# A change to a kernel

A Trainium2 kernel in raw Bass. Each change is traced through the code before it is run; then its result is given, and at the end why.

## The inputs

From the reference program:

~~~python
kernel_name = 'mk_macaron_d1_jaxref_r4_1d248c'
_drawn_inputs = setup_inputs
def setup_inputs(seed: int=0):
    np.random.seed(seed)
    _w = jnp.asarray
    def _L0_attn_setup():
        import jax, jax.numpy as jnp
        import numpy as np
        import math
        B, S, D = (4, 512, 256)
        H = 16
        HD = D // H
        DL = 64
        LAMBDA_DECAY = 0.01
        key = jax.random.key(seed)
        ks = jax.random.split(key, 8)
        sc = lambda fan_in: 1.0 / math.sqrt(fan_in)
        return {'x': jax.random.normal(ks[0], (B, S, D), dtype=jnp.float32), 'W_q': jax.random.normal(ks[1], (D, D), dtype=jnp.float32) * sc(D), 'W_k': jax.random.normal(ks[2], (D, D), dtype=jnp.float32) * sc(D), 'W_v': jax.random.normal(ks[3], (D, D), dtype=jnp.float32) * sc(D), 'W_o': jax.random.normal(ks[4], (D, D), dtype=jnp.float32) * sc(D), 'W_down_kv': jax.random.normal(ks[5], (D, DL), dtype=jnp.float32) * sc(D), 'W_up_k': jax.random.normal(ks[6], (DL, D), dtype=jnp.float32) * sc(DL), 'W_up_v': jax.random.normal(ks[7], (DL, D), dtype=jnp.float32) * sc(DL)}
    _L0_attn_in = _L0_attn_setup()
    def _L0_ffn_setup():
        import jax, jax.numpy as jnp
        import numpy as np
        EMBED = 256
        NUM_EXPERTS = 8
        TOP_K = 2
        key = jax.random.key(seed)
        ks = jax.random.split(key, 6)
        scale = EMBED ** (-0.5)
        return {'x': jax.random.normal(ks[0], (4, 1024, EMBED), jnp.float32), 'router_w': jax.random.normal(ks[1], (EMBED, NUM_EXPERTS), jnp.float32) * scale, 'router_b': jnp.zeros((NUM_EXPERTS,), jnp.float32), 'we_gate': jax.random.normal(ks[2], (NUM_EXPERTS, EMBED, EMBED), jnp.float32) * scale, 'we_up': jax.random.normal(ks[3], (NUM_EXPERTS, EMBED, EMBED), jnp.float32) * scale, 'we_down': jax.random.normal(ks[4], (NUM_EXPERTS, EMBED, EMBED), jnp.float32) * scale}
    _L0_ffn_in = _L0_ffn_setup()
    _d = {'L0_attn_x': _L0_attn_in['x'], 'L0_attn_W_q': _L0_attn_in['W_q'], 'L0_attn_W_k': _L0_attn_in['W_k'], 'L0_attn_W_v': _L0_attn_in['W_v'], 'L0_attn_W_o': _L0_attn_in['W_o'], 'L0_attn_W_down_kv': _L0_attn_in['W_down_kv'], 'L0_attn_W_up_k': _L0_attn_in['W_up_k'], 'L0_attn_W_up_v': _L0_attn_in['W_up_v'], 'L0_ffn_router_w': _L0_ffn_in['router_w'], 'L0_ffn_router_b': _L0_ffn_in['router_b'], 'L0_ffn_we_gate': _L0_ffn_in['we_gate'], 'L0_ffn_we_up': _L0_ffn_in['we_up'], 'L0_ffn_we_down': _L0_ffn_in['we_down']}
    _x0 = _d['L0_attn_x']
    _d['L0_attn_x'] = jax.random.normal(jax.random.fold_in(jax.random.key(seed), 1), (16, 1024, 256), dtype=_x0.dtype)
    del _x0
    return _d
def setup_inputs(seed=0):
    import zlib
    import numpy as np
    out = dict(_drawn_inputs(seed))
    spreads = {'L0_ffn_router_b': (0.0, 0.1)}
    factors = {}
    for name, (base, spread) in spreads.items():
        noise = np.random.default_rng([zlib.crc32(name.encode()), seed]).standard_normal(out[name].shape)
        drawn = base * np.exp(spread * noise) if base else spread * noise
        out[name] = jnp.asarray(drawn.astype(out[name].dtype))
    for name, factor in factors.items():
        out[name] = (out[name] * factor).astype(out[name].dtype)
    return out
~~~

## The kernel

This version passes the check below. Parts that the changes do not touch are left out, as marked.

~~~python
import concourse.bass as bass
from concourse import mybir
from contextlib import ExitStack
import numpy as np
F32 = mybir.dt.float32
BF16 = mybir.dt.bfloat16
F32R = mybir.dt.float32r
I32 = mybir.dt.int32
U32 = mybir.dt.uint32
ACT = mybir.ActivationFunctionType
ALU = mybir.AluOpType
AX = mybir.AxisListType
D = 256
S = 1024
# ... lines 15 to 18 left out
B = 16
# ... lines 20 to 26 left out
        self.engine, self.met = engine, {}
    def wait_ge(self, sem, n):
        if n > self.met.get(id(sem), 0):
            self.met[id(sem)] = n
            self.engine.wait_ge(sem, n)
class Signal:
    def __init__(self, sem, base):
        self.sem, self.base = sem, base
    def at(self, n):
        return self.sem, (self.base + n if n > 0 else 0)
class Signals:
    def __init__(self, nc, ctx):
        self.nc, self.ctx, self.sems, self.value = nc, ctx, {}, {}
    def new(self, name, total):
        if name not in self.sems:
            self.sems[name] = self.ctx.enter_context(self.nc.semaphore(name))
            self.value[name] = 0
        s = Signal(self.sems[name], self.value[name])
        self.value[name] += total
        return s
    def ring(self, name, totals):
        return [self.new(f"{name}{i}", n) for i, n in enumerate(totals)]
    def ends(self):
        return [(self.sems[k], v) for k, v in self.value.items()]
class Steps:
    def __init__(self, sem):
        self.sem, self.n = sem, 0
    def end(self, instruction):
        instruction.then_inc(self.sem, 1)
        self.n += 1
        return self.sem, self.n
def fence(w, ends):
    for sem, n in ends:
# ... lines 60 to 62 left out
class Moe:
    XB, Z, NX, NYB, CBF = 8, 4, 8, 6, 3
    def __init__(self, nc, sig, NT, xin, out, xs, ys, cst, w, begin, tag, tables=None, cuts=()):
# ... lines 66 to 76 left out
        NG, NB, Z, XB, NX, NYB, CBF = self.NG, self.NB, self.Z, self.XB, self.NX, self.NYB, self.CBF
        ctx = ExitStack()
        def sb(name, shape, dt=F32):
            return ctx.enter_context(nc.sbuf_tensor(tag + name, shape, dt))
# ... lines 81 to 84 left out
        self.ident = sb("ident", [128, 128])
# ... lines 86 to 91 left out
        self.P, self.EX, self.M = sb("P", [128, NT, 2]), sb("EX", [128, NT, 2]), sb("M", [128, NT, 2])
        self.X = sb("X", [128, XB, 4, D])
        self.xT = sb("xT", [128, Z, 2, 512])
        self.st, self.mv = sb("st", [128, Z, 4, 6]), sb("mv", [128, Z, 4, 2])
        self.ve, self.sq, self.rs = sb("ve", [128, Z, 4]), sb("sq", [128, Z, 4]), sb("rs", [128, Z, 4])
# ... lines 97 to 122 left out
        self.x_in = sig.ring("m_x_in", [16 * n for n in shares_of(NG, XB)])
# ... lines 124 to 129 left out
        self.var, self.root, self.normed = (sig.new("m_" + n, NG) for n in ("var", "root", "normed"))
# ... lines 131 to 135 left out
        self.rows, self.gate_diff, self.gate_exp, self.gates = (
            sig.new("m_" + n, 1) for n in ("rows", "gate_diff", "gate_exp", "gates"))
# ... lines 138 to 165 left out
    def sync(self, e, w):
        XB, NG, NX, NYB, NB = self.XB, self.NG, self.NX, self.NYB, self.NB
        fence(w, self.begin)
        for dst, src in ((self.ident[:], self.cst["ident"]), (self.trif[:], self.cst["tri"]),
                         (self.misc[:], self.cst["misc"]), (self.jf[:], self.cst["jf"]),
                         (self.rw[:], self.wt["rw"].rearrange("(k p) n -> p k n", p=128)),
                         (self.rb[:], self.wt["rb"].rearrange("(o n) -> o n", o=1).to_broadcast([128, E]))):
# ... lines 173 to 229 left out
        if not self.tables:
            late = range(self.cuts[-2], NG)
            for q in range(len(late) + 2):
                combine(late, q)
    def tensor(self, e, w, bank):
        NG, NB, Z = self.NG, self.NB, self.Z
# ... lines 236 to 309 left out
    def scalar(self, e, w, bank):
        NG, NB, Z = self.NG, self.NB, self.Z
# ... lines 312 to 347 left out
    def vector(self, e, w, bank, own):
# ... lines 349 to 359 left out
        for g in range(NG + 4):
# ... lines 361 to 404 left out
            if 0 <= (i := g - 1) < NG:
                z, xb = i % Z, i % self.XB
                sq, rs, ve = self.sq[:, z, :], self.rs[:, z, :], self.ve[:, z, :]
# ... lines 408 to 479 left out
        def add(groups, q):
# ... lines 481 to 513 left out
        if not self.tables:
            late = range(self.cuts[-2], NG)
            for q in range(len(late) + 2):
                add(late, q)
    def split_weight(self, e, w, i):
        dst = self.shares[i][1]
        w.wait_ge(*self.w_hi.at(i + 1))
        e.tensor_tensor(dst[1], self.wst[:, i % 2], dst[0].bitcast(F32), ALU.subtract).then_inc(self.w_lo.sem, 1)
    def results(self, e, w, own):
        P, T1, G = self.P, self.T1, self.G
        for x in range(E):
            for p in range(self.NH):
                tt = slice(4 * self.cuts[p], 4 * self.cuts[p + 1])
# ... lines 527 to 539 left out
    def gpsimd(self, e, w):
        NG = self.NG
        fence(w, self.begin)
        for g in range(NG):
            xb = g % self.XB
            w.wait_ge(*self.placed.at(g + 1))
            for t in range(4):
                for k in range(2):
                    e.indirect_dma_start(self.xs, bass.IndirectOffsetOnAxis(ap=self.idx[:, xb, t, k:k + 1], axis=0),
                                         self.X[:, xb, t, :], None).then_inc(self.scattered[xb].sem, 16)
        def gather(groups, q, blocks):
            for g in self.stage(groups, q)[0]:
                z = g % self.CBF
                for i in range(self.NYB):
                    w.wait_ge(*self.y_out[i].at(16 * shares_of(blocks, self.NYB)[i]))
                w.wait_ge(*self.rows.at(1))
                w.wait_ge(*self.added.at(g - self.CBF + 1))
                for t in range(4):
                    for k in range(2):
                        e.indirect_dma_start(
                            self.Y[:, z, 2 * t + k, :], None, self.ys[0:128 * blocks, :],
                            bass.IndirectOffsetOnAxis(ap=self.yi[:, 4 * g + t, k:k + 1], axis=0)).then_inc(self.y_in[z].sem, 16)
        if not self.tables:
            for j in range(self.NB + 2):
                if (q := self.early_at(j)) is not None:
                    gather(range(self.cuts[1]), q, self.NB0)
            for q in self.early_rest():
                gather(range(self.cuts[1]), q, self.NB0)
            late = range(self.cuts[-2], NG)
# ... lines 569 to 575 stand in the diff
        self.parts, self.mdram, self.cst, self.w, self.begin = parts, mdram, cst, w, begin
        self.NPAIR = NPAIR = B * H // 2
        NS, NP = self.NS, self.NP
        ctx = ExitStack()
        def sb(name, shape, dt=F32):
            return ctx.enter_context(nc.sbuf_tensor("at_" + name, shape, dt))
        self.qst, self.kst = sb("qst", [128, NS, 2, S], F32R), sb("kst", [128, NS, 2, S], F32R)
        self.P, self.Sd = sb("P", [128, NP, 512]), sb("Sd", [128, 4, 8, 128])
# ... lines 584 to 590 stand in the diff
        self.res, self.ob = sb("res", [128, 2, 512]), sb("ob", [128, 2, 512])
        self.ident, self.Dm = sb("ident", [128, 128]), sb("Dm", [128, 128])
        self.decay = sb("decay", [128, 2, S])
        self.wq, self.wk, self.wo = sb("wq", [128, 2, D]), sb("wk", [128, 2, D]), sb("wo", [128, 2, D])
        self.wd, self.wuk, self.wuv = sb("wd", [128, 2, DL]), sb("wuk", [DL, D]), sb("wuv", [DL, D])
# ... lines 596 to 598 left out
        self.st, self.mv = sb("st", [128, 6]), sb("mv", [128, 8, 2])
        self.ve, self.sq, self.rs = sb("ve", [128, 8]), sb("sq", [128, 8]), sb("rs", [128, 8])
        self.mx, self.mab = sb("mx", [128, 2, 2, 56]), sb("mab", [128, 2, 16])
        self.m = sb("m", [128, 2, 16])
        self.mT, self.mp = sb("mT", [16, 2, 128]), sb("mp", [16, 2, 2, 128], F32R)
        self.yib, self.gab = sb("yib", [128, 8, 2], U32), sb("gab", [128, 8, 2])
        self.rows = self.xT[:].rearrange("p k (t d) -> p (k t) d", d=D)
        ctx.close()
        self.plan = list(self.order())
# ... lines 608 to 614 stand in the diff
        self.ones_set, self.v_ones, self.v_zero = (sig.new("a_" + n, 1) for n in ("ones_set", "v_ones", "v_zero"))
        self.w_ready = sig.new("a_w_ready", 2)
        self.added, self.var, self.root, self.normed = (sig.new("a_" + n, B * k) for n, k in (("added", 2), ("var", 1), ("root", 1), ("normed", 1)))
        self.scaled, self.q_hi, self.q_lo = (sig.new("a_" + n, 8 * B) for n in ("scaled", "q_hi", "q_lo"))
        self.filled, self.taken = sig.new("a_filled", len(self.unit)), sig.new("a_taken", len(self.unit))
        self.s_filled, self.s_read = sig.new("a_s_filled", 16 * NPAIR), sig.new("a_s_read", 16 * NPAIR)
# ... lines 621 to 633 stand in the diff
                    return
                yield item
# ... lines 636 to 670 stand in the diff
        if b == 0:
            yield ("load", 0)
        for half in range(2):
            yield ("gather", b, half)
            yield from [None] * 10
# ... lines 676 to 702 left out
    def norm_order(self, p):
# ... lines 704 to 709 left out
        for ch in range(2):
            for k in range(2):
                yield from (None, ("oturn", b, ch, k))
            for t2 in range(2 * ch, 2 * ch + 2):
                yield from (None, ("out", b, t2), None, ("sum", b, t2))
                if t2 < 2:
                    yield ("res", b, t2 + 2)
    def number(self):
        self.unit = {}
        for item in self.plan:
# ... lines 720 to 727 stand in the diff
        return self.taken.at(self.unit[item] + 1)
# ... lines 729 to 735 stand in the diff
        runs = [(0, o, 128 * o + 128, 896 - 128 * o, 1), (896 - 128 * o, o + 1, 0, 128 * o + 128, 0)]
        out = []
        for col, t, key, n, side in runs:
            for c0 in (0, 512):
# ... lines 740 to 743 left out
    def turned_pieces(self, kb, qh):
        out = []
        for q0, n, side in ((0, 128 * kb, 0), (128 * kb + 128, 896 - 128 * kb, 1)):
            a, z = max(q0, 512 * qh), min(q0 + n, 512 * qh + 512)
            if z > a:
                out.append((a, z - a, side))
        return out
    def sync(self, e, w):
        NS, wt, cst = self.NS, self.w, self.cst
        fence(w, self.begin)
        def fold(a):
            return a.rearrange("(k p) n -> p k n", p=128)
        for dst, src in ((self.ident[:], cst["ident"]), (self.decay[:, 0], cst["decn"]), (self.decay[:, 1], cst["decp"]),
# ... lines 757 to 759 left out
            e.dma_start(dst, src).then_inc(self.loaded.sem, 16)
        for kind, *at in self.plan:
            if kind == "load":
                b = at[0]
                if b:
                    w.wait_ge(*self.full("turn", b - 1, 1, 1))
                    w.wait_ge(*self.added.at(2 * b))
                e.dma_start(self.XR[:], self.x0[b].rearrange("(t p) d -> p t d", p=128)).then_inc(self.x_in.sem, 16)
                e.dma_start(self.yib[:], self.tables[0][:, 8 * b:8 * b + 8, :]).then_inc(self.x_in.sem, 16)
                e.dma_start(self.gab[:], self.tables[1][:, 8 * b:8 * b + 8, :]).then_inc(self.x_in.sem, 16)
            if kind == "keep":
                b = at[0]
                w.wait_ge(*self.added.at(2 * b + 2))
                e.dma_start(self.x1[b].rearrange("(t p) d -> p t d", p=128), self.XR[:]).then_inc(self.x1_out.sem, 16)
            if kind == "send":
                b, i = at
                of, hf, ch = i // 4, i // 2 % 2, i % 2
                if b >= 2:
                    for s in range(NS):
                        w.wait_ge(*self.stacked[s].at(192 * len(range(s, 8 * (b - 1), NS))))
# ... lines 780 to 791 stand in the diff
                    for tile, of, part in ((self.kst, 1, (0, 1, 0)), (self.qst, 0, (0, 0, 1))):
                        for r, c in enumerate(part):
                            row = 64 * hh + 16 * r
                            e.dma_start(tile[row:row + 16, s].bitcast(F32), self.parts[b % 2, of, c, h]).then_inc(self.stacked[s].sem, 16)
            if kind == "msend":
# ... lines 797 to 799 left out
                e.dma_start(self.mdram[z], self.mp[:, z].bitcast(F32)).then_inc(self.m_out.sem, 16)
                w.wait_ge(*self.m_out.at(16 * (p + 1)))
                for hh in (1, 0):
                    for v in range(2):
                        e.dma_start(self.qst[64 * hh + 48:64 * hh + 50, s, v, :].bitcast(F32).rearrange("c (t q) -> c t q", q=128),
                                    self.mdram[z, 8 * hh:8 * hh + 8].rearrange("t c q -> c t q")).then_inc(self.m_rows[s].sem, 16)
            if kind == "res":
                b, t2 = at
                w.wait_ge(*self.x1_out.at(16 * (b + 1)))
# ... lines 809 to 816 left out
    def tensor(self, e, w, ps, bank):
        NS, NP, V = self.NS, self.NP, bank[7]
# ... lines 819 to 821 left out
        def scores(n, o, z):
            s, r = n // 2 % NS, 64 * (n % 2)
            w.wait_ge(*self.stacked[s].at(192 * (n // 2 // NS + 1)))
            w.wait_ge(*self.s_read.at(z - 1))
            ins = None
            for col, t, key, ln, side in self.score_pieces(o):
                if ins:
                    yield
                ins = e.matmul(ps[:, 1024 * (z % 2) + col:1024 * (z % 2) + col + ln], self.qst[r:r + 48, s, side, 128 * t:128 * t + 128],
# ... lines 831 to 848 stand in the diff
            if item in self.unit:
                a = self.unit[item]
                to = bank[4 + a % 3]
                w.wait_ge(*self.taken.at(a - 2))
            if kind == "weight" and at[0] < 2:
# ... lines 854 to 856 left out
                ins.then_inc(self.filled.sem, 1)
            if kind == "weight" and at[0] == 2:
# ... lines 859 to 863 left out
                ins.then_inc(self.filled.sem, 1)
            if kind == "turn":
                b, ch, k = at
                w.wait_ge(*self.normed.at(b + 1))
# ... lines 868 to 900 left out
            if kind == "norm":
# ... lines 902 to 905 left out
                ins.then_inc(self.filled.sem, 1)
            if kind == "oturn":
                b, ch, k = at
                w.wait_ge(*self.shared.at(8 * b + 8))
                for t in range(4):
                    ins = e.transpose(to[:, 128 * t:128 * t + 128], self.OT[:, 4 * ch + t, 128 * k:128 * k + 128], self.ident[:])
                ins.then_inc(self.filled.sem, 1)
            if kind == "out":
                b, t2 = at
                w.wait_ge(*self.result("oturn", b, t2 // 2, 1))
                for j in range(2):
                    t = 2 * (t2 % 2) + j
                    for k in range(2):
                        ins = e.matmul(to[:, D * j:D * j + D], self.OF[:, k, 128 * t:128 * t + 128], self.wo[:, k, :],
                                       start=(k == 0), stop=(k == 1))
# ... lines 921 to 936 stand in the diff
                w.wait_ge(*self.result("values", b, 3))
                w.wait_ge(*self.v_ones.at(1))
# ... lines 939 to 945 stand in the diff
                                 start=(kb == 0), stop=(kb == 7)).then_inc(self.weighed.sem, 1)
    def scalar(self, e, w, bank):
        NP = self.NP
        fence(w, self.begin)
        for item in self.plan:
            kind, *at = item
            if item in self.unit:
                a = self.unit[item]
                of = bank[4 + a % 3]
                w.wait_ge(*self.filled.at(a + 1))
            if kind == "weight" and at[0] < 2:
                e.activation(self.wT.rearrange("p (j i q) -> p j i q", j=2, i=2)[:, :, at[0], :],
                             of[:, 0:256].rearrange("p (j q) -> p j q", j=2), ACT.Copy).then_inc(self.taken.sem, 1)
            if kind == "weight" and at[0] == 2:
                e.activation(self.wkv[:], of[:, 0:128].rearrange("p (k n) -> p k n", k=2), ACT.Copy).then_inc(self.taken.sem, 1)
            if kind == "root":
                b = at[0]
                w.wait_ge(*self.var.at(b + 1))
                e.activation(self.sq[:], self.ve[:], ACT.Sqrt).then_inc(self.root.sem, 1)
            if kind == "turn":
                b, ch, k = at
                w.wait_ge(*self.added.at(2 * b + 2))
                if b:
                    w.wait_ge(*self.full("values", b - 1, 3))
                e.activation(self.xT[:, k, 512 * ch:512 * ch + 512], of, ACT.Copy).then_inc(self.taken.sem, 1)
            if kind == "latent":
                b, ch = at
                e.activation(self.lat[:, 512 * ch:512 * ch + 512], of[0:DL, :], ACT.Copy).then_inc(self.taken.sem, 1)
            if kind == "project":
                b, i = at
                w.wait_ge(*self.scaled.at(8 * b + i))
                e.activation(self.qr[:], of, ACT.Copy).then_inc(self.taken.sem, 1)
# ... lines 978 to 985 stand in the diff
                    w.wait_ge(*self.weighed.at(256 * (b - 1)))
                e.activation(self.V[:, b % 2, 2 * t2:2 * t2 + 2, :, 0:16], of.rearrange("p (t h d) -> p t h d", t=2, h=H), ACT.Copy).then_inc(self.taken.sem, 1)
            if kind == "mturn":
                p = at[0]
                w.wait_ge(*self.m_out.at(16 * (p - 1)))
                e.activation(self.mp[:, p % 2, 0, :], of[0:16, 0:128], ACT.Copy, scale=-1.0)
                e.activation(self.mT[:, p % 2, :], of[0:16, 0:128], ACT.Copy, scale=-1.0).then_inc(self.taken.sem, 1)
            if kind == "norm":
                p = at[0]
                w.wait_ge(*self.shared.at(p - 1))
                e.activation(self.On[:, p % 2], of, ACT.Copy).then_inc(self.taken.sem, 1)
            if kind == "oturn":
                b, ch, k = at
                if ch or b:
                    w.wait_ge(*self.full("out", b if ch else b - 1, 1 if ch else 3))
                e.activation(self.OF[:, k, :], of, ACT.Copy).then_inc(self.taken.sem, 1)
            if kind == "out":
                b, t2 = at
# ... lines 1004 to 1014 stand in the diff
                w.wait_ge(*(self.full("norm", p - 2) if p >= 2 else self.result("weight", 2)))
                e.activation(self.Ou[:, p % 2], bank[7], ACT.Copy).then_inc(self.ou_copied.sem, 1)
    def vector(self, e, w, ps, bank, own):
        XR, sq, rs, ve, mv = self.XR, self.sq, self.rs, self.ve, self.mv
        fence(w, self.begin)
        for r in (32, 96):
            ins = e.memset(self.kst[r:r + 32, :, :, :].bitcast(F32), 1.0)
        ins.then_inc(self.ones_set.sem, 1)
        e.memset(self.V[:, :, :, :, 16:17], 1.0).then_inc(self.v_ones.sem, 1)
        e.memset(bank[7], 0.0).then_inc(self.v_zero.sem, 1)
        w.wait_ge(*self.loaded.at(176))
        e.tensor_tensor(self.wk[:], self.wk[:], self.wv, ALU.add).then_inc(self.w_ready.sem, 1)
# ... lines 1027 to 1045 stand in the diff
                if t:
                    w.wait_ge(*last)
                k = own.end(e.bn_stats(self.st[:], XR[:, t, :]))
                w.wait_ge(*k)
                last = own.end(e.bn_aggr(mv[:, t, :], self.st[:]))
            if kind == "var":
                w.wait_ge(*last)
                e.tensor_scalar_add(ve[:], mv[:, :, 1], EPS).then_inc(self.var.sem, 1)
            if kind == "newton":
                b = at[0]
                w.wait_ge(*self.root.at(b + 1))
                k = own.end(e.reciprocal(rs[:], sq[:]))
                w.wait_ge(*k)
                k = own.end(e.tensor_tensor(sq[:], rs[:], rs[:], ALU.mult))
                w.wait_ge(*k)
                k = own.end(e.tensor_tensor(sq[:], sq[:], ve[:], ALU.mult))
# ... lines 1062 to 1093 stand in the diff
                w.wait_ge(*last_fold)
                k = own.end(e.tensor_reduce(self.mab[:, 0, :], self.mx[:, p % 2].rearrange("p h (t k) -> p (h t) k", k=7), op=ALU.max, axis=AX.X))
                w.wait_ge(*k)
                w.wait_ge(*self.shifted.at(2 * (p - 1)))
                if p >= 2:
                    w.wait_ge(*self.full("mturn", p - 2))
# ... lines 1100 to 1118 stand in the diff
        for kind, *at in self.plan:
            if kind == "gather":
                b, half = at
                w.wait_ge(*self.x_in.at(48 * (b + 1)))
                w.wait_ge(*self.added.at(2 * b + half))
                if b:
                    w.wait_ge(*self.full("values", b - 1, 3))
                for t in range(4):
# ... lines 1127 to 1132 stand in the diff
                w.wait_ge(*self.result("project", b, i))
                w.wait_ge(*self.q_lo.at(8 * b + i))
                e.tensor_tensor(qs[:], self.qr[:].rearrange("p (o t) -> p o t", o=1).to_broadcast([128, 2, 512]),
                                self.decay[:, :, 512 * ch:512 * ch + 512], ALU.mult).then_inc(self.scaled.sem, 1)
# ... lines 1137 to 1143 stand in the diff
                w.wait_ge(*self.m_max.at(p + 1))
                sd = self.Sd[:, n % 4]
                e.tensor_tensor(sd, sd, self.m[:, p % 2, 8 * hh:8 * hh + 8].rearrange("p (t o) -> p t o", o=1).to_broadcast([128, 8, 128]),
                                ALU.subtract).then_inc(self.shifted.sem, 1)
            if kind == "mlo":
                p = at[0]
                w.wait_ge(*self.result("mturn", p))
                e.tensor_tensor(self.mp[:, p % 2, 1, :], self.mT[:, p % 2, :], self.mp[:, p % 2, 0, :].bitcast(F32), ALU.subtract).then_inc(self.m_parts.sem, 1)
            if kind == "sum":
                b, t2 = at
                w.wait_ge(*self.result("out", b, t2))
                w.wait_ge(*self.res_in[t2 % 2].at(16 * (2 * b + t2 // 2 + 1)))
                e.tensor_tensor(self.ob[:, t2 % 2], self.ob[:, t2 % 2], self.res[:, t2 % 2], ALU.add).then_inc(self.summed.sem, 1)
# ... lines 1157 to 1170 left out
def program(nc, a, cst, out):
    x, wq, wk, wv, wo, wdn, wuk, wuv, rw, rb, eg, eu, ed = a
    NT = B * S // 128
    with ExitStack() as ctx:
        ps = ctx.enter_context(nc.psum_tensor("psum", [128, 4096], F32))
        bank = [ps[:, 512 * i:512 * i + 512] for i in range(8)]
# ... lines 1177 to 1181 left out
        mdram = nc.dram_tensor("mdram", [2, 16, 2, 128], F32).ap()
        tables = [nc.dram_tensor(f"table{i}", [128, NT, 2], dt).ap() for i, dt in enumerate((U32, F32))]
        we = {"rw": rw, "rb": rb, "g": eg, "u": eu, "d": ed}
        wa = {"q": wq, "k": wk, "v": wv, "o": wo, "down": wdn, "upk": wuk, "upv": wuv}
        def flat(t):
# ... lines 1187 to 1192 stand in the diff
        block = ctx.enter_context(nc.Block())
        @block.sync
        def _(e):
            w = Waits(e)
# ... lines 1197 to 1214 left out
        def _(e):
            w = Waits(e)
            m1.tensor(e, w, bank)
            att.tensor(e, w, ps, bank)
            m2.tensor(e, w, bank)
        @block.gpsimd
# ... lines 1221 to 1227 stand in the diff
    from concourse.bass_utils import run_bass_kernel_spmd as _run
    nc = _bacc.Bacc("TRN2", target_bir_lowering=False, num_devices=1)
    arrays, args = {}, []
    for name in _INS:
        v = np.ascontiguousarray(inputs[name])
        arrays[f"in_{name}"] = v
        args.append(nc.dram_tensor(f"in_{name}", v.shape, mybir.dt.from_np(v.dtype), kind="ExternalInput").ap())
    cst = {}
    for name, v in consts().items():
        arrays[f"const_{name}"] = v
        cst[name] = nc.dram_tensor(f"const_{name}", v.shape, F32, kind="ExternalInput").ap()
# ... lines 1239 to 1242 left out
~~~

## The check

Each version is built for the chip and then run in the instruction-level simulator with its race detector on. The run must end, and the outputs must be finite and agree with the reference within bounds. A version can fail by a data race, a semaphore race, a deadlock, NaN or inf, wrong values, a read of memory that it has not written, or a refusal by the build. The simulator fills memory that was never written with NaN and refuses most reads of bytes that still belong to an earlier tile.

## Change 1, to the kernel above

~~~diff
--- before.py
+++ after.py
@@ -569,7 +569,7 @@
             for q in range(len(late) + 2):
                 gather(late, q, self.NB)
 class Attention:
-    NS, NP, LEAD, DIAG = 3, 8, 6, 7
+    NS, NP, LEAD, DIAG = 3, 8, 3, 7
     ORDER = (0, 1, 2, 7, 3, 4, 5, 6)
     def __init__(self, nc, sig, x0, ys, tables, x1, x2, parts, mdram, cst, w, begin):
         self.nc, self.x0, self.ys, self.tables, self.x1, self.x2 = nc, x0, ys, tables, x1, x2
@@ -584,7 +584,7 @@
         self.V = sb("V", [128, 2, 8, H, 17])
         self.XR, self.xT, self.lat = sb("XR", [128, 8, D]), sb("xT", [128, 2, S]), sb("lat", [DL, S])
         self.qr, self.qs = sb("qr", [128, 512]), sb("qs", [128, 2, 512])
-        self.hl = sb("hl", [128, 2, 2, 512], F32R)
+        self.hl = sb("hl", [128, 2, 2, 2, 512], F32R)
         self.OT, self.OF = sb("OT", [128, 8, D]), sb("OF", [128, 2, 512])
         self.Ou, self.On = sb("Ou", [128, 2, 512]), sb("On", [128, 2, 512])
         self.rc = sb("rc", [128, 4, 4])
@@ -608,7 +608,7 @@
         self.number()
         self.loaded, self.x_in = sig.new("a_loaded", 16 * 11), sig.new("a_x_in", 48 * B)
         self.y_in, self.x1_out = sig.new("a_y_in", 256 * B), sig.new("a_x1_out", 16 * B)
-        self.m_out, self.parts_out = sig.new("a_m_out", 16 * NPAIR), sig.new("a_parts_out", 32 * 8 * B)
+        self.m_out, self.parts_out = sig.new("a_m_out", 16 * NPAIR), sig.ring("a_parts_out", [32 * 4 * B] * 2)
         self.stacked = sig.ring("a_stacked", [192 * n for n in shares_of(NPAIR, NS)])
         self.m_rows = sig.ring("a_m_rows", [64 * n for n in shares_of(NPAIR, NS)])
         self.res_in, self.res_out = sig.ring("a_res_in", [32 * B] * 2), sig.ring("a_res_out", [32 * B] * 2)
@@ -621,13 +621,14 @@
         self.shifted = sig.new("a_shifted", 2 * NPAIR)
         self.m_max, self.m_parts = sig.new("a_m_max", NPAIR), sig.new("a_m_parts", NPAIR)
         self.weighed, self.ou_copied, self.shared = sig.new("a_weighed", 32 * NPAIR), sig.new("a_ou_copied", NPAIR), sig.new("a_shared", NPAIR)
+        self.spread, self.inverse = sig.new("a_spread", B), sig.new("a_inverse", NPAIR)
         self.summed = sig.new("a_summed", 4 * B)
     def order(self):
         NPAIR, LEAD = self.NPAIR, self.LEAD
         yield from (("weight", 0), ("weight", 1), ("weight", 2))
         yield from (i for f in (self.gather_order, self.prep_order) for i in f(0) if i)
         ahead = [i for b in range(1, B) for i in ((b, self.gather_order(b)), (b, self.prep_order(b)))]
-        late, after, folding = [], [], 0
+        late, after = [], []
         def advance(queue):
             for item in queue[0][1]:
                 if item is None:
@@ -636,35 +637,36 @@
             queue.pop(0)
         for p in range(2):
             yield ("stack", p)
-        for s in range(-16 - LEAD, 16 * NPAIR + 4):
-            p, kb, half = s // 16, s % 16 // 2, s % 2
-            while after and after[0][0] <= s:
-                yield after.pop(0)[1]
-            if half and 0 < s - 1 <= 16 * NPAIR:
-                wp, wk = divmod((s - 1) // 2 - 1, 8)
+        for s in range(-8 - LEAD, 8 * NPAIR + 2):
+            p, kb = divmod(s, 8)
+            if kb == 0 and 2 <= p + 2 < NPAIR:
+                while ahead and ahead[0][0] <= (p + 2) // 8:
+                    yield from advance(ahead)
+                yield ("stack", p + 2)
+            z = s + 8 + LEAD
+            score = (z // 8, self.ORDER[z % 8]) if z < 8 * NPAIR else None
+            turn = (p, kb) if 0 <= s < 8 * NPAIR else None
+            if score or turn:
+                yield ("step", score, turn)
+            if score and score[1] == self.DIAG:
+                yield ("fold", score[0])
+            if score and z % 8 == 7:
+                yield ("max", score[0])
+                yield ("sub", 2 * score[0] + 1)
+            if 0 < s <= 8 * NPAIR:
+                wp, wk = divmod(s - 1, 8)
                 yield ("W", wp, wk)
                 if wk == 7:
                     late.append((wp, self.norm_order(wp)))
-            if s % 16 == 1 and 2 <= p + 2 < NPAIR:
-                while ahead and ahead[0][0] <= (p + 2) // 8:
-                    yield from advance(ahead)
-                yield ("stack", p + 2)
-            if late and (s % 2 == 0 or not ahead or s < 128 * (ahead[0][0] - 1)):
-                yield from advance(late)
-            elif ahead and s >= 128 * (ahead[0][0] - 1):
-                yield from advance(ahead)
-            z = s + 16 + LEAD
-            score = (2 * (z // 16) + z % 2, self.ORDER[z % 16 // 2]) if z < 16 * NPAIR else None
-            turn = (p, kb, 1 - half) if 0 <= s < 16 * NPAIR else None
-            if score or turn:
-                yield ("step", score, turn)
-            if folding:
-                yield ("fold", folding - 1)
-            folding = score[0] + 1 if score and score[1] == self.DIAG else 0
-            if score and z % 16 == 15:
-                yield ("max", z // 16)
-                yield ("sub", score[0])
-                after += [(s + 3, ("mturn", z // 16)), (s + 3, ("mlo", z // 16)), (s + 3, ("sub", score[0] - 1)), (s + 3, ("msend", z // 16))]
+            if after and after[0][0] <= s:
+                p_max = after.pop(0)[1]
+                yield from (("mturn", p_max), ("mlo", p_max), ("sub", 2 * p_max), ("msend", p_max))
+            if score and z % 8 == 7:
+                after.append((s + 1, score[0]))
+            for turn_of in ((late, ahead), (ahead, late)):
+                queue = next((q for q in turn_of if q and (q is late or s >= 64 * (q[0][0] - 1))), None)
+                if queue:
+                    yield from advance(queue)
         for _b, items in late:
             yield from (i for i in items if i)
     def gather_order(self, b):
@@ -720,8 +722,10 @@
             if item[0] in ("weight", "turn", "latent", "project", "values", "mturn", "norm", "oturn", "out"):
                 self.unit[item] = len(self.unit)
             if item[0] == "step" and item[2]:
-                for qh in range(2):
-                    self.unit["T", *item[2], qh] = len(self.unit)
+                p, kb = item[2]
+                for hh in (1, 0):
+                    for qh in (1 - kb // 4, kb // 4):
+                        self.unit["T", p, kb, hh, qh] = len(self.unit)
     def full(self, *item):
         return self.filled.at(self.unit[item] + 1)
     def result(self, *item):
@@ -729,7 +733,7 @@
     def ended(self, p):
         return self.full("T", p, 7, 0, 1) if p >= 0 else self.filled.at(0)
     def p_slot(self, p, kb, hh, qh):
-        return 32 * p + 4 * kb + 2 * (1 - hh) + qh
+        return 32 * p + 4 * kb + 2 * (1 - hh) + (qh ^ 1 - kb // 4)
     def score_pieces(self, o):
         if o == self.DIAG:
             return [(128 * t, t, 128 * t, 128, 0) for t in range(8)]
@@ -780,12 +784,13 @@
                 w.wait_ge(*self.q_lo.at(8 * b + i + 1))
                 for c in range(2):
                     dst = self.parts[b % 2, of, c, 8 * hf:8 * hf + 8].rearrange("h d v t -> (h d) v t")[:, :, 512 * ch:512 * ch + 512]
-                    e.dma_start(dst, self.hl[:, :, c, :].bitcast(F32)).then_inc(self.parts_out.sem, 16)
+                    e.dma_start(dst, self.hl[:, i % 2, :, c, :].bitcast(F32)).then_inc(self.parts_out[i % 2].sem, 16)
             if kind == "stack":
                 p = at[0]
                 b, s = p // 8, p % NS
                 w.wait_ge(*self.ones_set.at(1))
-                w.wait_ge(*self.parts_out.at(32 * 8 * (b + 1)))
+                for i in range(2):
+                    w.wait_ge(*self.parts_out[i].at(32 * 4 * (b + 1)))
                 w.wait_ge(*self.ended(p - NS))
                 for hh in range(2):
                     h = 2 * (p % 8) + hh
@@ -831,18 +836,24 @@
                                self.kst[r:r + 48, s, 1 - side, key:key + ln], start=True, stop=True)
             ins.then_inc(self.s_filled.sem, 1)
         def turned(p, kb, hh):
-            s, r = p % NS, 64 * hh
+            s, r, d = p % NS, 64 * hh, kb // 4
+            far, near = (self.unit["T", p, kb, hh, qh] for qh in (1 - d, d))
+            c = 128 * (kb % 4)
+            sd = self.Sd[:, (2 * p + hh) % 4, kb, :]
             w.wait_ge(*self.m_rows[s].at(64 * (p // NS + 1)))
-            for qh in range(2):
-                a = self.unit["T", p, kb, hh, qh]
-                w.wait_ge(*self.taken.at(a - 2))
-                runs = self.turned_pieces(kb, qh)
-                for q0, ln, side in runs:
-                    ins = e.matmul(bank[4 + a % 3][:, q0 - 512 * qh:q0 - 512 * qh + ln], self.kst[r:r + 50, s, side, 128 * kb:128 * kb + 128],
+            w.wait_ge(*self.taken.at(near - 2))
+            w.wait_ge(*self.shifted.at(2 * p + 2 - hh))
+            e.transpose(bank[4 + near % 3][:, c + r:c + r + 64], sd[r:r + 64], self.ident[r:r + 64, r:r + 64])
+            yield
+            for unit, qh in ((near, d), (far, 1 - d)):
+                for q0, ln, side in self.turned_pieces(kb, qh):
+                    ins = e.matmul(bank[4 + unit % 3][:, q0 - 512 * qh:q0 - 512 * qh + ln], self.kst[r:r + 50, s, side, 128 * kb:128 * kb + 128],
                                    self.qst[r:r + 50, s, 1 - side, q0:q0 + ln], start=True, stop=True)
-                    if q0 == runs[-1][0]:
-                        ins.then_inc(self.filled.sem, 1)
-                    yield
+                    if unit == near:
+                        yield
+            ins.then_inc(self.filled.sem, 1)
+            o = 64 - r
+            e.transpose(bank[4 + near % 3][:, c + o:c + o + 64], sd[o:o + 64], self.ident[o:o + 64, o:o + 64]).then_inc(self.filled.sem, 1)
         z = 0
         for item in self.plan:
             kind, *at = item
@@ -921,16 +932,11 @@
                 ins.then_inc(self.filled.sem, 1)
             if kind == "step":
                 score, turn = at
-                if turn:
-                    p, kb, hh = turn
-                    a = self.unit["T", p, kb, hh, kb // 4]
-                    w.wait_ge(*self.shifted.at(2 * p + 2 - hh))
-                    w.wait_ge(*self.taken.at(a - 2))
-                    e.transpose(bank[4 + a % 3][:, 128 * (kb % 4):128 * (kb % 4) + 128], self.Sd[:, (2 * p + hh) % 4, kb, :], self.ident[:])
-                work = ([scores(*score, z)] if score else []) + ([turned(*turn)] if turn else [])
-                z += 1 if score else 0
-                while work:
-                    work = [g for g in work if next(g, 1) != 1]
+                for hh in range(2):
+                    work = ([scores(2 * score[0] + hh, score[1], z + hh)] if score else []) + ([turned(*turn, 1 - hh)] if turn else [])
+                    while work:
+                        work = [g for g in work if next(g, 1) != 1]
+                z += 2 if score else 0
             if kind == "W":
                 p, kb = at
                 b = p // 8
@@ -939,7 +945,7 @@
                 w.wait_ge(*self.v_zero.at(1))
                 w.wait_ge(*self.ou_copied.at(p))
                 for hh in (1, 0):
-                    for qh in range(2):
+                    for qh in (1 - kb // 4, kb // 4):
                         w.wait_ge(*self.result("T", p, kb, hh, qh))
                         c = 32 * (2 * hh + qh)
                         e.matmul(V[c:c + 17, :], self.V[:, b % 2, kb, 2 * (p % 8) + hh, :], self.P[:, self.p_slot(p, kb, hh, qh) % NP, :],
@@ -978,8 +984,8 @@
             if kind == "hi":
                 j = 8 * at[0] + at[1]
                 w.wait_ge(*self.scaled.at(j + 1))
-                w.wait_ge(*self.parts_out.at(32 * j))
-                e.activation(self.hl[:, :, 0, :], self.qs[:], ACT.Copy).then_inc(self.q_hi.sem, 1)
+                w.wait_ge(*self.parts_out[j % 2].at(32 * (j // 2)))
+                e.activation(self.hl[:, j % 2, :, 0, :], self.qs[:], ACT.Copy).then_inc(self.q_hi.sem, 1)
             if kind == "values":
                 b, t2 = at
                 if b >= 2:
@@ -1004,11 +1010,13 @@
                 w.wait_ge(*self.res_out[t2 % 2].at(16 * (2 * b + t2 // 2)))
                 e.activation(self.ob[:, t2 % 2], of, ACT.Copy).then_inc(self.taken.sem, 1)
             if kind == "step" and at[1]:
-                for qh in range(2):
-                    i, a = self.p_slot(*at[1], qh), self.unit["T", *at[1], qh]
-                    w.wait_ge(*self.filled.at(a + 1))
-                    w.wait_ge(*self.weighed.at(i - NP + 1))
-                    e.activation(self.P[:, i % NP, :], bank[4 + a % 3], ACT.Exp).then_inc(self.taken.sem, 1)
+                p, kb = at[1]
+                for hh in (1, 0):
+                    for qh in (1 - kb // 4, kb // 4):
+                        i, a = self.p_slot(p, kb, hh, qh), self.unit["T", p, kb, hh, qh]
+                        w.wait_ge(*self.filled.at(a + 1))
+                        w.wait_ge(*self.weighed.at(i - NP + 1))
+                        e.activation(self.P[:, i % NP, :], bank[4 + a % 3], ACT.Exp).then_inc(self.taken.sem, 1)
             if kind == "W" and at[1] == 7:
                 p = at[0]
                 w.wait_ge(*self.weighed.at(32 * p + 32))
@@ -1027,19 +1035,6 @@
         e.tensor_scalar_mul(self.wq[:], self.wq[:], 1.0 / 16.0).then_inc(self.w_ready.sem, 1)
         last, z = None, 0
         for kind, *at in self.plan:
-            if kind == "add":
-                b, half, k = at
-                w.wait_ge(*self.x_in.at(48 * (b + 1)))
-                w.wait_ge(*self.y_in.at(128 * (2 * b + half + 1)))
-                if k:
-                    w.wait_ge(*last)
-                for t in range(4):
-                    tt = 4 * half + t
-                    ins = e.scalar_tensor_tensor(XR[:, tt, :], self.rows[:, 2 * t + k, :], self.gab[:, tt, k:k + 1], XR[:, tt, :], ALU.mult, ALU.add)
-                if k:
-                    ins.then_inc(self.added.sem, 1)
-                else:
-                    last = own.end(ins)
             if kind == "stats":
                 b, t = at
                 w.wait_ge(*self.added.at(2 * b + 2))
@@ -1062,32 +1057,26 @@
                 w.wait_ge(*k)
                 k = own.end(e.tensor_scalar(sq[:], sq[:], -0.5, 1.5, ALU.mult, ALU.add))
                 w.wait_ge(*k)
-                last = own.end(e.tensor_tensor(rs[:], rs[:], sq[:], ALU.mult))
-            if kind == "center":
-                b, t = at
-                w.wait_ge(*last)
-                w.wait_ge(*self.x1_out.at(16 * (b + 1)))
-                ins = e.tensor_scalar(XR[:, t, :], XR[:, t, :], mv[:, t, 0:1], rs[:, t:t + 1], ALU.subtract, ALU.mult)
-                if t == 7:
-                    ins.then_inc(self.normed.sem, 1)
+                e.tensor_tensor(rs[:], rs[:], sq[:], ALU.mult).then_inc(self.spread.sem, 1)
             if kind == "step" and at[0]:
-                n, o = at[0]
-                p, hh = n // 2, n % 2
-                of = ps[:, 1024 * (z % 2):1024 * (z % 2) + 1024].rearrange("p (b k) -> p b k", k=128)
-                w.wait_ge(*self.s_filled.at(z + 1))
-                if o == self.DIAG:
-                    if p >= 2:
-                        w.wait_ge(*self.full("T", p - 2, 7, hh, 1))
-                    e.tensor_tensor(self.Sd[:, n % 4], of, self.Dm[:].rearrange("p (o k) -> p o k", o=1).to_broadcast([128, 8, 128]),
-                                    ALU.mult).then_inc(self.s_read.sem, 1)
-                else:
-                    w.wait_ge(*self.m_max.at(p - 1))
-                    e.tensor_reduce(self.mx[:, p % 2, hh, 8 * o:8 * o + 8], of, op=ALU.max, axis=AX.X).then_inc(self.s_read.sem, 1)
-                z += 1
+                p, o = at[0]
+                for hh in range(2):
+                    of = ps[:, 1024 * hh:1024 * hh + 1024].rearrange("p (b k) -> p b k", k=128)
+                    w.wait_ge(*self.s_filled.at(z + hh + 1))
+                    if o == self.DIAG:
+                        if p >= 2:
+                            w.wait_ge(*self.full("T", p - 2, 7, hh, 1))
+                        e.tensor_tensor(self.Sd[:, (2 * p + hh) % 4], of, self.Dm[:].rearrange("p (o k) -> p o k", o=1).to_broadcast([128, 8, 128]),
+                                        ALU.mult).then_inc(self.s_read.sem, 1)
+                    else:
+                        w.wait_ge(*self.m_max.at(p - 1))
+                        e.tensor_reduce(self.mx[:, p % 2, hh, 8 * o:8 * o + 8], of, op=ALU.max, axis=AX.X).then_inc(self.s_read.sem, 1)
+                z += 2
             if kind == "fold":
-                n = at[0]
-                w.wait_ge(*self.s_read.at(16 * (n // 2) + 2 * self.ORDER.index(self.DIAG) + n % 2 + 1))
-                last_fold = own.end(e.tensor_reduce(self.mab[:, 1, 8 * (n % 2):8 * (n % 2) + 8], self.Sd[:, n % 4], op=ALU.max, axis=AX.X))
+                p = at[0]
+                w.wait_ge(*self.s_read.at(z))
+                for hh in range(2):
+                    last_fold = own.end(e.tensor_reduce(self.mab[:, 1, 8 * hh:8 * hh + 8], self.Sd[:, (2 * p + hh) % 4], op=ALU.max, axis=AX.X))
             if kind == "max":
                 p = at[0]
                 w.wait_ge(*self.s_read.at(z))
@@ -1100,19 +1089,10 @@
                 e.tensor_tensor(self.m[:, p % 2, :], self.mab[:, 0, :], self.mab[:, 1, :], ALU.max).then_inc(self.m_max.sem, 1)
             if kind == "share":
                 p = at[0]
-                on = self.On[:, p % 2].rearrange("p (t c x) -> p t c x", t=4, c=4)
                 w.wait_ge(*self.result("norm", p))
                 w.wait_ge(*self.shared.at(p))
-                k = own.end(e.reciprocal(self.rc[:], on[:, :, :, 16]))
-                w.wait_ge(*k)
-                if p >= 8:
-                    w.wait_ge(*self.full("oturn", p // 8 - 1, 1, 1))
-                for qh in range(2):
-                    ins = e.tensor_tensor(self.OT[:, 4 * qh:4 * qh + 4, 32 * (p % 8):32 * (p % 8) + 32].rearrange("p t (h x) -> p t h x", h=2),
-                                          on.rearrange("p t (h q) x -> p t h q x", q=2)[:, :, :, qh, 0:16],
-                                          self.rc[:].rearrange("p t (h q) -> p t h q", q=2)[:, :, :, qh:qh + 1].to_broadcast([128, 4, 2, 16]), ALU.mult)
-                ins.then_inc(self.shared.sem, 1)
-    def gpsimd(self, e, w):
+                e.reciprocal(self.rc[:], self.On[:, p % 2].rearrange("p (t c x) -> p t c x", t=4, c=4)[:, :, :, 16]).then_inc(self.inverse.sem, 1)
+    def gpsimd(self, e, w, own):
         fence(w, self.begin)
         qs, hl = self.qs, self.hl
         w.wait_ge(*self.loaded.at(176))
@@ -1127,6 +1107,36 @@
                     for k in range(2):
                         e.indirect_dma_start(self.rows[:, 2 * t + k, :], None, self.ys,
                                              bass.IndirectOffsetOnAxis(ap=self.yib[:, 4 * half + t, k:k + 1], axis=0)).then_inc(self.y_in.sem, 16)
+            if kind == "add":
+                b, half, k = at
+                w.wait_ge(*self.y_in.at(128 * (2 * b + half + 1)))
+                y = self.rows.rearrange("p (t k) d -> p t k d", k=2)[:, :, k]
+                x = self.XR[:, 4 * half:4 * half + 4]
+                got = own.end(e.tensor_tensor(y, y, self.gab[:, 4 * half:4 * half + 4, k:k + 1].to_broadcast([128, 4, D]), ALU.mult))
+                w.wait_ge(*got)
+                ins = e.tensor_tensor(x, x, y, ALU.add)
+                if k:
+                    ins.then_inc(self.added.sem, 1)
+                else:
+                    w.wait_ge(*own.end(ins))
+            if kind == "center":
+                b, t = at
+                w.wait_ge(*self.spread.at(b + 1))
+                w.wait_ge(*self.x1_out.at(16 * (b + 1)))
+                ins = e.tensor_scalar(self.XR[:, t, :], self.XR[:, t, :], self.mv[:, t, 0:1], self.rs[:, t:t + 1], ALU.subtract, ALU.mult)
+                if t == 7:
+                    ins.then_inc(self.normed.sem, 1)
+            if kind == "share":
+                p = at[0]
+                on = self.On[:, p % 2].rearrange("p (t h q x) -> p t h q x", t=4, h=2, q=2)
+                w.wait_ge(*self.inverse.at(p + 1))
+                if p >= 8:
+                    w.wait_ge(*self.full("oturn", p // 8 - 1, 1, 1))
+                for qh in range(2):
+                    ins = e.tensor_tensor(self.OT[:, 4 * qh:4 * qh + 4, 32 * (p % 8):32 * (p % 8) + 32].rearrange("p t (h x) -> p t h x", h=2),
+                                          on[:, :, :, qh, 0:16], self.rc[:].rearrange("p t (h q) -> p t h q", q=2)[:, :, :, qh:qh + 1].to_broadcast([128, 4, 2, 16]),
+                                          ALU.mult)
+                ins.then_inc(self.shared.sem, 1)
             if kind == "scale":
                 b, i = at
                 ch = i % 2
@@ -1137,7 +1147,7 @@
             if kind == "lo":
                 j = 8 * at[0] + at[1]
                 w.wait_ge(*self.q_hi.at(j + 1))
-                e.tensor_tensor(hl[:, :, 1, :], qs[:], hl[:, :, 0, :].bitcast(F32), ALU.subtract).then_inc(self.q_lo.sem, 1)
+                e.tensor_tensor(hl[:, j % 2, :, 1, :], qs[:], hl[:, j % 2, :, 0, :].bitcast(F32), ALU.subtract).then_inc(self.q_lo.sem, 1)
             if kind == "sub":
                 n = at[0]
                 p, hh = n // 2, n % 2
@@ -1187,6 +1197,7 @@
             return t.rearrange("b s d -> (b s) d")
         sig = Signals(nc, ctx)
         own = Steps(ctx.enter_context(nc.semaphore("dve_steps")))
+        pool_own = Steps(ctx.enter_context(nc.semaphore("pool_steps")))
         m1 = Moe(nc, sig, NT, flat(x), None, xs, ys, cst, we, [], "m1", tables)
         att = Attention(nc, sig, x, ys[0:128 * 264, :], tables, x1, x2, parts, mdram, cst, wa, sig.ends())
         m2 = Moe(nc, sig, NT, flat(x2), flat(out), xs, ys, cst, we, sig.ends(), "m2", cuts=(22,))
@@ -1221,7 +1232,7 @@
         def _(e):
             w = Waits(e)
             m1.gpsimd(e, w)
-            att.gpsimd(e, w)
+            att.gpsimd(e, w, pool_own)
             m2.gpsimd(e, w)
 def kernel(**inputs):
     import concourse.bacc as _bacc
~~~

### Trace

1. Hunks in order.
 - `LEAD` goes from 6 to 3. `hl` gains a slot axis, adding 8 KiB per partition.
 - `parts_out` becomes a ring of two. `spread` and `inverse` are new semaphores.
 - `order()` now walks whole steps of 8 per pair, with both heads in each.
 - Units are renumbered ("T", p, kb, hh, far then near), and `p_slot` follows.
 - `send`, `stack`, `hi` and `lo` use the two `hl` slots.
 - `turned` makes two 64-row transposes into the near bank (banks 4–6). `step`, `W` and the Exp loop follow the new order.
 - Vector loses `add`, `center` and most of `share`; `fold` handles both heads.
 - GpSimd gains `add`, `center` and `share`, with the new semaphore `pool_steps`.

2. Space. The printed tensors sum as follows: qst and kst 49152, P 16384, Sd 16384, V 17408, XR, xT and lat 20480, qr and qs 6144, hl 16384, OT and OF 12288, Ou and On 8192, res and ob 8192, decay 8192. Constants, weights and small tensors add about 14.3 KB. The total is near 194 KB, against about 212,800 usable bytes. The left-out lines 596–598 appear to hold small weight buffers. A gap of well over 10 KB remains.

3. Numbering. For kb=0, d=0: `far` is qh=1 and `near` is qh=0, so near = far+1. `p_slot` uses `qh ^ 1 - kb//4`, which parses as `qh ^ (1 - kb//4)`: far gives 0 and near gives 1. For kb=7, d=1: far qh=0 gives 0^0=0 and near gives 1. PE (`turned(*turn, 1 - hh)`, hh=1 then 0), Exp and `W` all use this order, so `filled`, `taken` and `weighed` count the right units.

4. PSUM slot reuse in `turned`. One wait, `taken.at(near - 2)`, covers units up to near-3. The near bank was last held by near-3 and the far bank by near-4, so both are free. `far` receives `filled` on its last matmul, and `near` receives it on the second transpose, in that order. The far half is always a single 512-column piece: kb=3 gives 512..1024 and kb=4 gives 0..512. The near half always has at least one piece: kb=4 gives 640..1024 and kb=7 gives 512..896. The two transposes write c+r..c+r+64 and c+o..c+o+64, which together make the diagonal block. All 512 columns are therefore written before Exp reads them.

5. Transpose operands. `sd[r:r+64]` is [64,128], the identity block is [64,64] on the same partitions, and the output is [128,64]. Starts at 0 and 64 are legal row tiles. All matmuls in these banks use start=True and accumulate nothing, so cleared bits do no harm.

6. Can the two row tiles collide in the near bank? The second transpose uses row tile o, while the near matmuls used r. The Trainium skill's PSUM page warns that different row tiles may not write one bank at once. Between them stands the far matmul: 512 columns, on row tile r, in another bank. The TensorE page says matmuls start and complete in program order. The transpose therefore starts no earlier than the far matmul, which needs row tile r after the near stream. Only a drain tail could overlap. Scores run on the other row tile, but in banks 0–3. This remains the narrowest point.

7. Deadlock in the step pipeline. Exp of step s needs `weighed.at(i - 7)`, which is W of step s-2, and that is issued in the plan right after step s-1. PE in step s needs at most the first Exp of step s. W(s-1) needs Exps of step s-1, which need only W(s-3). The chain advances.

8. Score lead. z = s+11. DIAG of pair P sits at z=8P+3, s=8P-8; its wait on T(P-2,7) was issued at s=8P-9. `max` of P comes at s=8P-4; `mturn`, `mlo`, `sub` and `msend` come at 8P-3; T(P,0) comes at 8P. For P=0 these are -4, -3 and 0. `stack(P)` comes at s=8P-16 and its scores start at 8P-11; its wait `ended(P-3)` is the unit of s=8P-17. The last `max` (P=127) is at s=1012, inside the range.

9. `late` against `Ou`. `full("norm", p - 2)` must stand in the plan before W(p,7) at s=8p+8. norm_order(p-2) is queued at 8p-8, and late advances at least once per iteration. The printed tail of a batch's last pair has 12 breaks and lines 704–709 are left out. Roughly 15 iterations leave the next pair's norm ahead of its limit of 24.

10. `hl` slots. `hi` j=0 and 1 wait for 0; j=2 waits for `parts_out[0]` at 32; j=9 waits for `parts_out[1]` at 128. Each send adds 32 to its parity, and the next send on that parity needs this `hi`, so no later DMA can fill the count. `stack` waits for 128(b+1) on both. Batch b+1 starts only at s≥64b, after stack(8b) at 64b-16.

11. `add` on GpSimd. The removed `x_in` wait is met by `gather`, earlier on this queue. `y_in.at(128*(2*b+half+1))` covers 8 DMAs. The product is waited for through `got`, and k=0's sum is waited for before k=1 touches x. `rows` index 2t+k matches the (t k) split. The next gather waits for `added.at(2*b+half)`. All operands are SBUF.

12. `center` waits for `spread` and `x1_out`. `spread` follows the stats through `last`, `var` and `root`, so DVE has finished reading XR. Could the next batch overwrite `rs` or `mv` too early? Its stats need `added`, hence load, hence `turn`, hence `normed`, which closes it. `last` in `var` still comes from the stats.

13. `share`. DVE writes `rc` after `shared.at(p)`, GpSimd reads it after `inverse.at(p+1)`, and ACT overwrites On after `shared.at(p-1)`. The OT reuse wait on `oturn` moved with the write. The view (t h q x) has x=32 and equals the old one.

14. `fold` waits for `s_read.at(z)` after z rises by 2, so both Sd writes are complete. Since z is even at each step, bank offset 1024*hh equals PE's `z % 2`. `max` waits for `last_fold`. `mx` reuse keeps `m_max.at(p-1)`.

15. Weighing. No ordering gap, wrong count or cycle turned up. The riskiest access is the second half transpose into the near bank from the other row tile, separated by the far matmul ending in `ins.then_inc(self.filled.sem, 1)`. A bank conflict there is the main alternative, and a plan-order hang through left-out lines comes next. The forecast is a pass.

Verdict before the run: it passes the check (chance of passing: 80 in 100).

### Result

The version failed with a data race.

~~~text
PsumBankConflict: PSUM bank conflict (core 0): PE WRITE(psum) and the earlier PE WRITE(psum) both use PSUM bank 6, partitions 0-31, and nothing orders them: the earlier instruction is PE instruction #5119 and engine PE is only synchronized with PE instructions through #5112. PSUM collision: two Tensor Engine matmuls from different row tiles (stationary operands at SBUF partitions 64 and 0, tiling mode 64x128) write the same PSUM bank quadrant (partitions 0-127 and 0-127) without ordering. The PE array runs different row tiles of one tiling mode concurrently; on trn2 this is NRT error 1004 (PSUM_COLLISION) at 4 or more fp32 columns per matmul and silently wrong sums at 1-2 columns.
Prior Instruction I-67497 :  PE Matmult out=[dt.float32@psum_set+3200:[[4096, 128], [1, 384]]] in=[dt.float32r@at_qst_set+393344:[[6144, 50], [1, 384]], dt.float32r@at_kst_set+394240:[[6144, 50], [1, 128]]] start_tensor_calc=True stop_tensor_calc=True tile_size=(64, 128) tile_position=(64, 0) 
Current Instruction I-67500 :  PE Matmult out=[dt.float32@psum_set+3072:[[4096, 128], [1, 64]]] in=[dt.float32@at_ident_set:[[128, 64], [1, 64]], dt.float32@at_Sd_set+1024:[[4096, 64], [1, 128]]] start_tensor_calc=True stop_tensor_calc=True is_transpose=True tile_size=(64, 128) tile_position=(0, 0)  update:S[a_filled]++1
~~~

## Trying a fix

The prior write is the near matmul of `kb=0`: PSUM columns 3200 to 3583, 384 wide, row tile 64. The current write is the second half transpose: columns 3072 to 3135, row tile 0. Both lie in bank 6. With `hh=1`, `r=64` and `o=0`, which the new split in `turned` brought in. Step 6 saw the pair but took the far matmul between them for an order; row tiles of one mode run concurrently, and PE knows its own work only through #5112. The repair can supply a completion wait. The far matmul raises `filled` to `far + 1` and follows the near matmuls in the queue, so PE can wait for that count. Near-bank reuse by later units is already ordered through `taken`, and score banks keep one row tile per head.

~~~diff
--- before.py
+++ after.py
@@ -853,4 +853,5 @@
                         yield
             ins.then_inc(self.filled.sem, 1)
+            w.wait_ge(*self.filled.at(far + 1))
             o = 64 - r
             e.transpose(bank[4 + near % 3][:, c + o:c + o + 64], sd[o:o + 64], self.ident[o:o + 64, o:o + 64]).then_inc(self.filled.sem, 1)
~~~

The wait places the first half transpose and all near matmuls before the write from the other row tile. It cannot block itself: the counted far matmul is already issued, and the next `filled` increment follows the wait. No space or total changes. The run stopped at an early turned block, so a later fault in the reordered plan or in the work moved to GpSimd may still be hidden; that is the main risk. Chance of passing: 79 in 100.

The patched version passed the check.

The run confirms the wait: the version passes, though it was not run on a chip. It cures the fault, because `far + 1` is raised by a matmul queued behind all near matmuls. That is one matmul more than the bank needs, so the second transpose can no longer overlap the far matmul's end. Score pieces still queued behind it, five of a head's eight in a `DIAG` step, also wait. The half transposes stay.

## Why change 1 failed

The deciding rule is in the message and on the PSUM page of the Trainium skill: writes from different row tiles of one tiling mode into one bank quadrant need an order that software supplies. That their columns are disjoint does not help, because the bank and its quadrants are shared.

The kernel before the change wrote the diagonal block with one 128-row transpose through `self.ident[:]`, not with two 64-row tiles. The matmuls that followed it into that bank all had the row tile of one head.

Whether the writes actually overlap on a chip, with the far matmul between, is not run; if they do, the page gives error 1004.

The trace in hindsight. Step 6 found the exact pair and cited the right rule, then closed it with "Between them stands the far matmul" and "Only a drain tail could overlap". It took in-order start and end on PE for an order between writes. The TensorE page also has matmuls of different row groups running concurrently, about 4 ns apart at the start, and says that one matmul's drain overlaps the next one's fill. Monotone ends do not stop overlap either.

The far matmul has row tile `r`; standing in the queue, it does not make row tile `o` wait for the near matmul's last write. In the `turned` of change 1, no `wait_ge` stands between the near matmuls and the last `e.transpose`; that was visible beforehand. Step 15 named this as the riskiest access but took `ins.then_inc(self.filled.sem, 1)` as the closing line, an increment that PE did not wait for there. The patched version adds that wait.

Step 5 says too much with "All matmuls in these banks use start=True and accumulate nothing": the `out` matmuls write the same three banks with `start=(k == 0)` and do accumulate. Its conclusion stands, because each group runs from its start to its stop before the next start into its bank.

To carry over. When matmuls or transposes from different row tiles of one tiling mode write the same quadrant of one PSUM bank, look for a semaphore wait on the earlier write's completion, or an explicit drain, before the later write; PE program order and an intervening matmul in another bank supply neither. Splitting a full-height transpose into row tiles is one way to bring such a pair in.
